# A separate PE-transpose path for the last FFN tile's hidden activations, plus reordered waits in the scatter

A Trainium2 kernel in raw Bass, reviewed for correctness before it was run.

## The reference

~~~python
import numpy as np
import jax
import jax.numpy as jnp
def _softmax(x, axis=-1):
    return jax.nn.softmax(x, axis=axis)
def _gelu(x):
    return jax.nn.gelu(x, approximate=True)
def _silu(x):
    return jax.nn.silu(x)
def _sigmoid(x):
    return jax.nn.sigmoid(x)
def _layernorm(x, axis=-1, eps=1e-05):
    m = jnp.mean(x, axis=axis, keepdims=True)
    v = jnp.var(x, axis=axis, keepdims=True)
    return (x - m) / jnp.sqrt(v + eps)
def _scatter_add(tgt, idx, src, axis=0):
    return tgt.at[idx].add(src)
def _segment_sum(src, seg, n):
    return jax.ops.segment_sum(src, seg, n)
kernel_name = 'mk_xattn_ffn_d1_seqx_r4_268c5f'
def setup_inputs(seed: int=0):
    np.random.seed(seed)
    _w = jnp.asarray
    def _rec_inputs():
        import jax
        import jax.numpy as jnp
        _rk = jax.random.key(seed)
        x = -0.0002928 + 1 * jax.random.normal(jax.random.fold_in(_rk, 1), (2, 1024, 256), jnp.float32)
        _lenS = 1024 - jax.random.randint(jax.random.fold_in(_rk, 7), (2,), 0, max(1, 1024 // 4) + 1, jnp.int32)
        _lenS2 = 77 - jax.random.randint(jax.random.fold_in(_rk, 8), (2,), 0, max(1, 77 // 4) + 1, jnp.int32)
        _ctx_1024P = jax.random.normal(jax.random.fold_in(_rk, 11), (2, 16, 256), jnp.float32)
        _ctx_1024c = jax.random.dirichlet(jax.random.fold_in(_rk, 511), 0.3 * jnp.ones((16,), jnp.float32), (2, 77))
        _ctx_1024t = jnp.einsum('bsk,bkd->bsd', _ctx_1024c, _ctx_1024P)
        _ctx_1024t = _ctx_1024t * jax.lax.rsqrt(jnp.mean(jnp.square(_ctx_1024t)) + 1e-12) * 0.953939
        ctx_1024 = -1.39393e-06 + 0.999914 * (_ctx_1024t + 0.3 * jax.random.normal(jax.random.fold_in(_rk, 611), (2, 77, 256), jnp.float32))
        _validS = jnp.arange(1024)[None, :] < _lenS[:, None]
        _validS2 = jnp.arange(77)[None, :] < _lenS2[:, None]
        _causal = jnp.tril(jnp.ones((1024, 1024), dtype=bool))
        mask_BxSxS2_bk1 = jnp.broadcast_to(_validS2[:, None, :], (2, 1024, 77))
        return (x, ctx_1024, mask_BxSxS2_bk1)
    x, ctx_1024, mask_BxSxS2_bk1 = _rec_inputs()
    def _L0_xattn_setup():
        import jax, jax.numpy as jnp
        import numpy as np
        DIM = 256
        HEADS = 16
        DIM_HEAD = 64
        INNER = HEADS * DIM_HEAD
        B, N = (2, 512)
        key = jax.random.key(seed)
        ks = jax.random.split(key, 8)
        q = jax.random.normal(ks[0], (B, N, DIM), dtype=jnp.float32)
        k = jax.random.normal(ks[1], (B, N, DIM), dtype=jnp.float32)
        v = jax.random.normal(ks[2], (B, N, DIM), dtype=jnp.float32)
        causal = jnp.triu(jnp.ones((N, N), dtype=jnp.bool_), k=1)
        mask = jnp.broadcast_to(causal, (B, N, N))
        s = 0.02
        Wq = jax.random.normal(ks[3], (DIM, INNER), dtype=jnp.float32) * s
        Wk = jax.random.normal(ks[4], (DIM, INNER), dtype=jnp.float32) * s
        Wv = jax.random.normal(ks[5], (DIM, INNER), dtype=jnp.float32) * s
        Wo = jax.random.normal(ks[6], (INNER, DIM), dtype=jnp.float32) * s
        bo = jnp.zeros((DIM,), dtype=jnp.float32)
        return {'q': q, 'k': k, 'v': v, 'mask': mask, 'Wq': Wq, 'Wk': Wk, 'Wv': Wv, 'Wo': Wo, 'bo': bo}
    _L0_xattn_all = _L0_xattn_setup()
    _L0_xattn_in = {k: v for k, v in _L0_xattn_all.items() if k in ('Wq', 'Wk', 'Wv', 'Wo', 'bo')}
    del _L0_xattn_all
    def _L0_ffn_setup():
        import jax, jax.numpy as jnp
        import numpy as np
        TOP_K = 2
        ROUTE_SCALE = 1.0
        EPS = 1e-20
        key = jax.random.key(seed)
        ks = jax.random.split(key, 8)
        dim, hid, E, X = (256, 704, 8, 1)
        std = 0.02
        x = jax.random.normal(ks[0], (2, 512, dim), dtype=jnp.float32)
        w1 = jax.random.normal(ks[1], (E, hid, dim), dtype=jnp.float32) * std
        w2 = jax.random.normal(ks[2], (E, dim, hid), dtype=jnp.float32) * std
        w3 = jax.random.normal(ks[3], (E, hid, dim), dtype=jnp.float32) * std
        new_w1 = jax.random.normal(ks[4], (X, hid, dim), dtype=jnp.float32) * std
        new_w2 = jnp.zeros((X, dim, hid), dtype=jnp.float32)
        new_w3 = jax.random.normal(ks[5], (X, hid, dim), dtype=jnp.float32) * std
        gate_weight = jax.random.normal(ks[6], (E, dim), dtype=jnp.float32) * std
        new_gate_weight = jax.random.normal(ks[7], (X, dim), dtype=jnp.float32) * std
        gate_bias = jnp.zeros((X,), dtype=jnp.float32)
        return dict(x=x, w1=w1, w2=w2, w3=w3, new_w1=new_w1, new_w2=new_w2, new_w3=new_w3, gate_weight=gate_weight, new_gate_weight=new_gate_weight, gate_bias=gate_bias)
    _L0_ffn_all = _L0_ffn_setup()
    _L0_ffn_in = {k: v for k, v in _L0_ffn_all.items() if k in ('w1', 'w2', 'w3', 'new_w1', 'new_w2', 'new_w3', 'gate_weight', 'new_gate_weight', 'gate_bias')}
    del _L0_ffn_all
    return {'x': x, 'ctx_1024': ctx_1024, 'mask_BxSxS2_bk1': mask_BxSxS2_bk1, 'L0_xattn_Wq': _L0_xattn_in['Wq'], 'L0_xattn_Wk': _L0_xattn_in['Wk'], 'L0_xattn_Wv': _L0_xattn_in['Wv'], 'L0_xattn_Wo': _L0_xattn_in['Wo'], 'L0_xattn_bo': _L0_xattn_in['bo'], 'L0_ffn_w1': _L0_ffn_in['w1'], 'L0_ffn_w2': _L0_ffn_in['w2'], 'L0_ffn_w3': _L0_ffn_in['w3'], 'L0_ffn_new_w1': _L0_ffn_in['new_w1'], 'L0_ffn_new_w2': _L0_ffn_in['new_w2'], 'L0_ffn_new_w3': _L0_ffn_in['new_w3'], 'L0_ffn_gate_weight': _L0_ffn_in['gate_weight'], 'L0_ffn_new_gate_weight': _L0_ffn_in['new_gate_weight'], 'L0_ffn_gate_bias': _L0_ffn_in['gate_bias']}
def reference(x, ctx_1024, mask_BxSxS2_bk1, L0_xattn_Wq, L0_xattn_Wk, L0_xattn_Wv, L0_xattn_Wo, L0_xattn_bo, L0_ffn_w1, L0_ffn_w2, L0_ffn_w3, L0_ffn_new_w1, L0_ffn_new_w2, L0_ffn_new_w3, L0_ffn_gate_weight, L0_ffn_new_gate_weight, L0_ffn_gate_bias):
    import jax
    import jax.numpy as jnp
    def _L0_xattn_ref(q, k, v, mask, Wq, Wk, Wv, Wo, bo):
        import jax, jax.numpy as jnp
        import numpy as np
        DIM = 256
        HEADS = 16
        DIM_HEAD = 64
        INNER = HEADS * DIM_HEAD
        B, N = (2, 512)
        h, d = (HEADS, DIM_HEAD)
        scale = d ** (-0.5)
        b, n, _ = q.shape
        def heads_split(x):
            return x.reshape(b, -1, h, d).transpose(0, 2, 1, 3)
        qh = heads_split(q @ Wq)
        kh = heads_split(k @ Wk)
        vh = heads_split(v @ Wv)
        dots = jnp.einsum('bhid,bhjd->bhij', qh, kh) * scale
        mask_value = -jnp.finfo(dots.dtype).max
        dots = jnp.where(mask[:, None, :, :], mask_value, dots)
        attn = jax.nn.softmax(dots, axis=-1)
        out = jnp.einsum('bhij,bhjd->bhid', attn, vh)
        out = out.transpose(0, 2, 1, 3).reshape(b, n, h * d)
        out = out @ Wo + bo
        return out
    def _L0_ffn_ref(x, w1, w2, w3, new_w1, new_w2, new_w3, gate_weight, new_gate_weight, gate_bias):
        import jax, jax.numpy as jnp
        import numpy as np
        TOP_K = 2
        ROUTE_SCALE = 1.0
        EPS = 1e-20
        bs, slen, dim = x.shape
        x_flat = x.reshape(-1, dim)
        ew1 = jnp.concatenate([w1, new_w1], axis=0)
        ew2 = jnp.concatenate([w2, new_w2], axis=0)
        ew3 = jnp.concatenate([w3, new_w3], axis=0)
        gate = jnp.concatenate([gate_weight, new_gate_weight], axis=0)
        e_orig = w1.shape[0]
        e_tot = gate.shape[0]
        bias = jnp.concatenate([jnp.zeros((e_orig,), x.dtype), gate_bias])
        scores = jax.nn.sigmoid((x_flat @ gate.T + bias).astype(jnp.float32))
        top_scores, selected = jax.lax.top_k(scores, TOP_K)
        top_scores = top_scores / (jnp.sum(top_scores, axis=-1, keepdims=True) + EPS)
        top_scores = top_scores * ROUTE_SCALE
        onehot = jax.nn.one_hot(selected, e_tot, dtype=jnp.float32)
        cw = jnp.einsum('tk,tke->te', top_scores, onehot)
        out = jnp.zeros_like(x_flat)
        for e in range(e_tot):
            h = jax.nn.silu(x_flat @ ew1[e].T) * (x_flat @ ew3[e].T)
            out = out + cw[:, e:e + 1] * (h @ ew2[e].T)
        return out.reshape(bs, slen, dim)
    x = x + _L0_xattn_ref(_layernorm(x, axis=-1), ctx_1024, ctx_1024, mask_BxSxS2_bk1, L0_xattn_Wq, L0_xattn_Wk, L0_xattn_Wv, L0_xattn_Wo, L0_xattn_bo)
    x = x + _L0_ffn_ref(_layernorm(x, axis=-1), L0_ffn_w1, L0_ffn_w2, L0_ffn_w3, L0_ffn_new_w1, L0_ffn_new_w2, L0_ffn_new_w3, L0_ffn_gate_weight, L0_ffn_new_gate_weight, L0_ffn_gate_bias)
    return x
_drawn_inputs = setup_inputs
def setup_inputs(seed=0):
    import zlib
    import numpy as np
    out = dict(_drawn_inputs(seed))
    spreads = {'L0_xattn_bo': (0.0, 0.1), 'L0_ffn_new_w2': (0.0, 0.273)}
    factors = {'L0_xattn_Wq': 6.908,
     'L0_xattn_Wk': 6.908,
     'L0_ffn_w1': 2.95,
     'L0_ffn_w2': 2.789,
     'L0_ffn_w3': 2.767}
    for name, (base, spread) in spreads.items():
        noise = np.random.default_rng([zlib.crc32(name.encode()), seed]).standard_normal(out[name].shape)
        drawn = base * np.exp(spread * noise) if base else spread * noise
        out[name] = jnp.asarray(drawn.astype(out[name].dtype))
    for name, factor in factors.items():
        out[name] = (out[name] * factor).astype(out[name].dtype)
    return out
~~~

## The kernel before

This version passed the check below.

Parts that the change does not touch are left out, as marked.

~~~python
from contextlib import ExitStack
import itertools
import numpy as np
import concourse.bass as bass
from concourse import mybir
F32, F16, BF16 = mybir.dt.float32, mybir.dt.float16, mybir.dt.bfloat16
I32, U32, U8 = mybir.dt.int32, mybir.dt.uint32, mybir.dt.uint8
ALU = mybir.AluOpType
ACT = mybir.ActivationFunctionType
AX = mybir.AxisListType
P = 128
B, N, D = 2, 1024, 256
T = B * N
J = 77
HEADS, DH = 16, 64
INNER = HEADS * DH
HJ = HEADS * J
HJP = 1280
NCH = HJP // P
PAIRS = HEADS // 2
PJ = 2 * J
KD = D // P
E9 = 9
HID = 704
HC = 6
HB = 2 * HID // P
HCUT = HID // P * P
NT = T // P
TPB = NT // B
NF = (2 * T - E9) // P + E9
TR = T + 2 * P
W13C = KD * 2 * HID
WC = W13C + HC * D
EARLY = 7
SLOTS = 3
# ... lines 36 to 38 left out
FAR = 65536.0
QC = WC // 4
SC_H = [6, 6, 4]
LN_EPS = 1e-5
SP_P, SP_B, SP_W = 1024.0, 64.0, 64.0
MASKED = -3.0e38
Z_ONE = 16.635532
C_ID, C_TRI, C_IOTA, C_LT, C_TOK, C_P = 0, 128, 256, 384, 465, 481
C_ALL = 483
def at_least(eng, sem, n):
    if n > 0:
        eng.wait_ge(sem, n)
def build(nc, x, ctxT, mask, wq, wk, wv, wo, bo, wt, gate, gbias, consts, out):
    with ExitStack() as ctx:
        def sb(name, shape, dt):
            return ctx.enter_context(nc.sbuf_tensor(name, shape, dt))
        def sem(name):
            return ctx.enter_context(nc.semaphore(name))
# ... lines 57 to 59 left out
        xn2_rows = nc.dram_tensor("xn2_rows", [TR, D], F32, kind="Internal").ap()
# ... lines 61 to 80 left out
        WORK = 37328
        work = sb("work", [P, WORK], mybir.dt.uint8)
        ps = ctx.enter_context(nc.psum_tensor("ps", [P, 8, 512], F32))
# ... lines 84 to 90 left out
        LATE = EARLY * 2 * WC
# ... lines 92 to 124 left out
        ROUTE = o
        xbuf, o = view(work, o, [2, D], F32)
        xnb, o = view(work, o, [2, D], F32)
        ROUTE_MID = o
        ebuf0, o = view(work, o, [HJP], F32)
        ROUTE_END = o
# ... lines 131 to 185 left out
        R = {}
# ... lines 187 to 204 left out
        assert max(o, o2) <= ROUTE_END, (o, o2, ROUTE_END)
        con_in, bc_in, ctx_in, mask_in = (sem(n) for n in ("con_in", "bc_in", "ctx_in", "mask_in"))
        wk_in, wq_in, wv_in = sems("wk_in", 2), sems("wq_in", 4), sems("wv_in", 2)
        wo_in, xall_in, half_mm = sems("wo_in", 2), sems("xall_in", 3), sem("half_mm")
        setup = sem("setup")
        cpy = sem("cpy")
        mask_ok = sem("mask_ok")
        stats1, stat1_ok, rstd1 = sem("stats1"), sem("stat1_ok"), sem("rstd1")
        vz_ok, kv_mm, k_ok = (sem(n) for n in ("vz_ok", "kv_mm", "k_ok"))
        v_half = sems("v_half", 2)
        a_mm, a_hi_ok, a_lo_ok = sem("a_mm"), sem("a_hi_ok"), sem("a_lo_ok")
        b_mm, b_hi_ok, b_lo_ok = sem("b_mm"), sem("b_hi_ok"), sem("b_lo_ok")
        w_in = sems("w_in", SLOTS)
        w_sc_ok, w_hi_ok, w_lo_ok = sem("w_sc_ok"), sem("w_hi_ok"), sem("w_lo_ok")
        x_in, xr_in = sems("x_in", 2), sems("xr_in", 2)
        x1_out, xn2_out, xn2_late = sems("x1_out", 2), sems("xn2_out", 2), sems("xn2_late", 2)
        xn_ok, xt_mm, xh_ok, xl_ok, sc_mm = (sem(n) for n in ("xn_ok", "xt_mm", "xh_ok", "xl_ok", "sc_mm"))
        max_ok, sub_ok, exp_ok, sum_ok, rec_ok, norm_ok = (sem(n) for n in (
            "max_ok", "sub_ok", "exp_ok", "sum_ok", "rec_ok", "norm_ok"))
        pt_mm, ph_ok, pl_ok, out_mm, xb_ok, x1_ok = (sem(n) for n in ("pt_mm", "ph_ok", "pl_ok", "out_mm", "xb_ok", "x1_ok"))
        st_ok, mv_ok, ve_ok, rstd_ok, xn2_ok = (sem(n) for n in ("st_ok", "mv_ok", "ve_ok", "rstd_ok", "xn2_ok"))
        xn2t_mm, xn2t_ok, gate_mm, lg_ok = (sem(n) for n in ("xn2t_mm", "xn2t_ok", "gate_mm", "lg_ok"))
        rt = sem("rt")
        cut_ok, max8_ok = sem("cut_ok"), sem("max8_ok")
        x0_mm, x0h_ok, x0l_ok = sem("x0_mm"), sem("x0h_ok"), sem("x0l_ok")
        s16_ok, rank_mm, top_ok, sig_ok, v1_ok, u1_ok, v2_ok, map_mm, idx_ok, eid_ok, tab_ok, held_ok = (sem(n) for n in (
            "s16_ok", "rank_mm", "top_ok", "sig_ok", "v1_ok", "u1_ok", "v2_ok", "map_mm", "idx_ok", "eid_ok", "tab_ok", "held_ok"))
        zero_ok, zero_out, clear = sem("zero_ok"), sem("zero_out"), sem("clear")
        g_in, s_out = sems("g_in", 2), sems("s_out", 2)
        fxh_ok, fxl_ok, w13_mm, silu_ok, h_ok = (sem(n) for n in (
            "fxh_ok", "fxl_ok", "w13_mm", "silu_ok", "h_ok"))
        hh_ok, hl_ok, w2_mm, y_ok = (sem(n) for n in ("hh_ok", "hl_ok", "w2_mm", "y_ok"))
        xt_in, ht_in = sems("xt_in", 2), sems("ht_in", 2)
        xv = x.rearrange("(i p) d -> i p d", p=P)
        LAG_OUT, LAG_X1, LAG_XN2, LAG_G = 2, 3, 4, 5
        W_STEP = 2
        W_PRE = 4
        WARM, WARM_IDS, WARM_OUT = 40, 30, 16
        def on(s, lag):
            return 0 <= s - lag < NT
        def cap(n):
            return min(n, NT)
        F_FIRST, F_LAST = -3, NF + 5
        Y_BANKS = (7, 4)
        def onf(s, lag):
            return 0 <= s - lag < NF
        def turned(eng, t):
            n = t // 2 + (t % 2)
            if t >= 0 and n > 0:
                eng.wait_ge(xt_in[t % 2], 16 * n)
        W_LAST = W_STEP + 2 * EARLY - W_PRE // 2
        def on_w(n):
            return W_STEP <= n < W_LAST
        def w_at(n):
            return W_PRE + 2 * (n - W_STEP)
        def w_place(c):
            if c < W_PRE:
                return 4 * EARLY - W_PRE + c
            return (c - W_PRE + 4) % (4 * EARLY - 4) if c < 4 * EARLY else c
        def w_chunk(c, plane):
            q = w_place(c)
            off = (q // 4) * 2 * WC + plane * WC + (q % 4) * QC
            return w_all[:, off:off + QC]
        def stored(eng, i):
            if i < 0:
                return
            if i < K1:
                eng.wait_ge(xn2_out[i % 2], 16 * (i // 2 + 1))
            else:
                eng.wait_ge(xn2_late[i % 2], 16 * ((i - K1) // 2 + 1))
        def head_col(h):
            return (h % 2 * PAIRS + h // 2) * J
        def chunk_heads(c, r):
            base = r * PAIRS * J
            lo, hi = max(c * P - base, 0), min((c + 1) * P - base, PAIRS * J)
            return range(lo // J, (hi - 1) // J + 1) if lo < hi else range(0)
        def b_bank(k):
            return ps[:, B_BANKS[k], :].rearrange("p (b d) -> p b d", b=B)
        K_BANKS, A_BANKS, V_BANKS = (4, 5, 6, 7), (0, 1, 2, 3), (4, 5, 6)
        B_CHUNKS, B_BANKS = (0, 5, 1, 6, 2, 8, 3, 7, 4, 9), (3, 4, 5, 6, 3, 4, 3, 4, 5, 6)
        RANK_BANK, ID_BANK, CW_BANK, X0_BANK = (0, 5), (1, 6), 5, 4
        WARM_BANK, WARM_LATE = 5, 2
        X_CUTS = (0, 2, 4, NT)
        S_CUTS = (0, 2, 4, 8, 12, NT)
        def rank_of(ph):
            n = (K1 if ph == 0 else NT) + 1
            return ps[:, RANK_BANK[ph], 0:n * E9].rearrange("p (i e) -> p i e", e=E9)
        def map_of(ph):
# ... lines 293 to 297 left out
        def _(sp):
# ... lines 299 to 310 left out
            for g in range(4):
# ... lines 312 to 315 left out
                if g == 1:
                    sp.dma_start(con[:], consts).then_inc(con_in, 16)
                    load_wv(0)
            load_wv(1)
# ... lines 320 to 348 left out
            def store_xn2(i):
                sp.wait_ge(xn2_ok, i + 1)
                landed = xn2_out[i % 2] if i < K1 else xn2_late[i % 2]
                sp.dma_start(xn2_rows[i * P:(i + 1) * P, :], xn2b[:, i % 2]).then_inc(landed, 16)
            def step(n):
                if on(n, -2) and n >= 0:
                    load_x(n + 2)
                if on(n, LAG_X1 + 1):
# ... lines 357 to 360 left out
                    load_xr(n - 1)
                if n == 1:
                    load_w(W_PRE - 1)
                if W_STEP <= n + 1 < W_LAST:
                    load_w(w_at(n + 1))
                    load_w(w_at(n + 1) + 1)
                if n == W_LAST:
                    load_w(4 * EARLY)
                    load_w(4 * EARLY + 1)
                if n == W_LAST + 1:
                    load_w(4 * EARLY + 2)
            for n in range(NT + 1):
                step(n)
            store_x1(NT - 3)
            store_xn2(NT - 4)
            store_x1(NT - 2)
            store_xn2(NT - 3)
            load_w(4 * EARLY + 3)
            store_x1(NT - 1)
            store_xn2(NT - 2)
            def turn_hidden(t):
                at_least(sp, w2_mm, t - 1)
                sp.wait_ge(hl_ok, t + 1)
                sp.dma_start_transpose(out=ht[:, t % 2], in_=hs[:, t % 2]).then_inc(ht_in[t % 2], 16)
            def turn_tokens(t):
                at_least(sp, w13_mm, 4 * (t - 1))
                sp.wait_ge(fxl_ok, t)
                sp.dma_start_transpose(out=xt[:, t % 2], in_=xs[:, t % 2]).then_inc(xt_in[t % 2], 16)
            def fstep(n):
                if n == -1:
                    sp.wait_ge(out_mm, NT)
                if n == 1:
                    sp.wait_ge(x1_ok, NT)
                    for k in range(2):
                        sp.wait_ge(x1_out[k], 16 * NT // 2)
                if onf(n, 1):
                    turn_hidden(n - 1)
                if onf(n, -2) and n > -2:
                    turn_tokens(n + 2)
                if n == -1:
                    store_xn2(NT - 1)
                    load_w(4 * E9 - 4)
                    load_w(4 * E9 - 3)
# ... lines 404 to 409 left out
            for k in range(2):
                sp.wait_ge(s_out[k], 16 * (NF // 2))
        @block.tensor
        def _(pe):
            def head_values(w, m, bank):
# ... lines 415 to 418 left out
            def key_side(m):
                pe.wait_ge(k_ok, PAIRS if m >= 2 else m + 1)
                pe.wait_ge(wq_in[m // 2], 16)
                at_least(pe, a_lo_ok, 2 * m - 2)
# ... lines 423 to 441 left out
            def make_b(g):
# ... lines 443 to 449 left out
                for i in range(len(even)):
                    end = i == len(even) - 1
                    mm = b_product(*even[i], start=(i == 0), stop=(end and not rest))
                    if end:
                        mm.then_inc(half_mm if rest else b_mm, 1)
                    mm = b_product(*odd[i], start=(i == 0), stop=end)
                    if end:
# ... lines 457 to 634 left out
            drain()
            def weights(off, n):
                return w_all[:, bass.ds(off, n)]
            def up(t, wbase, after_gates):
                if t == 0:
                    pe.wait_ge(x0l_ok, 1)
                else:
                    turned(pe, t)
                half = HID // 2
                for c in range(4):
                    if c < 2:
                        at_least(pe, silu_ok, 2 * t + (c - 1))
                    else:
                        at_least(pe, h_ok, 2 * t + (c - 3))
                    for k in range(KD):
                        for n, (block, pl) in enumerate(((k, 0), (KD + k, 0), (k, 1))):
                            off = pl * WC + k * 2 * HID + c * half
                            mm = pe.matmul(ps[:, c, 0:half], xt[:, t % 2, block, :], weights(wbase + off, half),
                                           start=(k == 0 and n == 0), stop=(k == KD - 1 and n == 2))
                    mm.then_inc(w13_mm, 1)
                    if c == 1:
                        after_gates()
            def down(t, wbase):
                at_least(pe, y_ok, t - 1)
                pe.wait_ge(ht_in[t % 2], (t // 2) * 16 + 16)
                for c in range(HC):
                    terms = ((c, 0), (HC + c, 0), (c, 1)) if c < HC - 1 else ((c, 0), (c, 1))
                    for n, (block, pl) in enumerate(terms):
                        mm = pe.matmul(ps[:, Y_BANKS[t % 2], 0:D], ht[:, t % 2, block, :],
                                       weights(wbase + (pl * WC + W13C + c * D), D),
                                       start=(c == 0 and n == 0), stop=(c == HC - 1 and n == 1))
                mm.then_inc(w2_mm, 1)
            def expert(t):
                pe.wait_ge(eid_ok, 1 if t < NF1 else 2)
                return pe.value_load(eid[0:1, t:t + 1], min_val=0, max_val=E9 - 1)
            eids = {0: expert(0)}
            def next_expert(t):
                if t < NF:
                    eids[t] = expert(t)
            pe.wait_ge(w_lo_ok, 4 * EARLY)
            for s in range(NF + 2):
                if s < NF:
                    if s < 8:
                        pe.wait_ge(w_lo_ok, eids[s] * 4 + 4)
                    elif s == 8:
                        pe.wait_ge(w_lo_ok, 4 * E9)
                    up(s, eids[s] * (2 * WC), lambda: next_expert(s + 1))
                if s == 0:
                    gate_turn(NT - 1)
                    gate_logits(NT - 1)
                if s == 2:
                    pe.wait_ge(lg_ok, NT)
                    first_weights()
                if s == 3:
                    ranks(1)
                if s == 10:
                    second_map()
                if s >= 2:
                    down(s - 2, eids.pop(s - 2) * (2 * WC))
        @block.scalar
        def _(act):
            def a_high(h):
                act.wait_ge(a_mm, h + 1)
                act.activation(a_hi[:, :, :, head_col(h):head_col(h) + J],
                               ps[:, A_BANKS[h % 4], 0:KD * B * J].rearrange("p (k b j) -> p k b j", k=KD, b=B),
                               ACT.Copy).then_inc(a_hi_ok, 1)
            def v_even(m):
                rows, j0 = slice(0, DH), head_col(2 * m)
                act.wait_ge(kv_mm, PAIRS + m + 1)
                act.activation(vz[rows, m % 3, :, j0:j0 + J],
                               ps[rows, V_BANKS[m % 3], 0:B * J].rearrange("p (b j) -> p b j", b=B),
                               ACT.Copy).then_inc(v_half[0], 1)
            for m in range(PAIRS):
                act.wait_ge(kv_mm, m + 1)
                act.activation(kt[:, m, :], ps[:, K_BANKS[m % 4], 0:B * J], ACT.Copy).then_inc(k_ok, 1)
            def b_high(g):
                act.wait_ge(b_mm, 2 * g + 2)
                for k in (2 * g, 2 * g + 1):
                    act.activation(b_hi[:, :, B_CHUNKS[k], :], b_bank(k), ACT.Copy, scale=SP_B).then_inc(b_hi_ok, 1)
            def normalise(i):
                at_least(act, x_in[i % 2], (i // 2) * 16)
                at_least(act, xt_mm, i - 1)
                act.wait_ge(rstd1, 4 * sum(i >= c for c in S_CUTS[:-1]))
                src = x_all[:, i] if i < 2 else xbuf[:, i % 2]
                act.activation(xnb[:, i % 2], src, ACT.Identity, bias=nmr_all[:, i:i + 1],
                               scale=rstd_all[:, i:i + 1]).then_inc(xn_ok, 1)
            def w_high(c):
                act.wait_ge(w_in[c % SLOTS], c // SLOTS * 16 + 16)
                act.activation(stage[:, c % SLOTS, :], stage[:, c % SLOTS, :], ACT.Copy, scale=SP_W).then_inc(w_sc_ok, 1)
                act.wait_ge(w_sc_ok, c + 1)
                act.activation(w_chunk(c, 0), stage[:, c % SLOTS, :], ACT.Copy).then_inc(w_hi_ok, 1)
            def w_direct(c):
                act.wait_ge(w_in[c % SLOTS], c // SLOTS * 16 + 16)
                act.activation(w_chunk(c, 0), stage[:, c % SLOTS, :], ACT.Copy, scale=SP_W).then_inc(w_hi_ok, 1)
            def x_high(i):
                act.wait_ge(xt_mm, i + 1)
                at_least(act, sc_mm, 3 * (i - 1))
                act.activation(x_h[:, i % 2], ps[:, 7, 0:D].rearrange("p (k t) -> p k t", k=KD), ACT.Copy).then_inc(xh_ok, 1)
            def exp(i):
                act.wait_ge(sub_ok, 3 * i + 3)
                act.activation(ebuf[i % 2][:, 0:HJ], ebuf[i % 2][:, 0:HJ], ACT.Exp, scale=DH ** -0.5).then_inc(exp_ok, 1)
            def p_high(i):
                at_least(act, out_mm, i)
                for g, (c0, c1) in enumerate(((0, 4), (4, 8), (8, 10))):
                    act.wait_ge(pt_mm, 3 * i + g + 1)
                    act.activation(pt_h[:, c0:c1, :], ps[:, 3 + g, 0:(c1 - c0) * P].rearrange("p (c t) -> p c t", t=P),
                                   ACT.Copy, scale=SP_P).then_inc(ph_ok, 1)
            def gate_copy(i):
                act.wait_ge(xn2t_mm, i + 1)
                at_least(act, gate_mm, i)
                act.activation(xn2t, ps[:, 7, 0:D].rearrange("p (k t) -> p k t", k=KD), ACT.Copy).then_inc(xn2t_ok, 1)
            def sigmoids():
                act.wait_ge(top_ok, NT)
                act.activation(R["sgm"], top_val[:, 0:2 * NT].rearrange("p (i k) -> p k i", k=2), ACT.Sigmoid).then_inc(sig_ok, 1)
            def step(n):
# ... lines 750 to 774 left out
                if n == W_STEP + (4 * EARLY - 4 - W_PRE) // 2:
                    act.wait_ge(stat1_ok, len(S_CUTS) - 1)
                if n == NT - 1:
                    gate_copy(n - LAG_G)
# ... lines 779 to 789 left out
            def first_high():
                act.wait_ge(x0_mm, 1)
                act.activation(xt[:, 0, 0:KD, :], ps[:, X0_BANK, 0:D].rearrange("p (k t) -> p k t", k=KD),
                               ACT.Copy).then_inc(x0h_ok, 1)
            def key_pair(m):
                a_high(2 * m)
# ... lines 796 to 815 left out
            w_direct(4 * EARLY)
            p_high(NT - 1)
            gate_copy(NT + 1 - LAG_G)
            w_direct(4 * EARLY + 1)
            first_high()
            gate_copy(NT - 3)
            w_direct(4 * EARLY + 2)
            def fx_high(t):
                turned(act, t - 2)
                act.wait_ge(g_in[t % 2], (t // 2) * 16 + 16)
                act.activation(xs[:, t % 2, 0:D], xg[:, t % 2], ACT.Copy).then_inc(fxh_ok, 1)
            def silu(t):
                at_least(act, hl_ok, t - 1)
                for c in range(2):
                    act.wait_ge(w13_mm, 4 * t + c + 1)
                    act.activation(sg[:, t % 2, c * HID // 2:(c + 1) * HID // 2], ps[:, c, 0:HID // 2], ACT.Silu,
                                   scale=1.0 / SP_W).then_inc(silu_ok, 1)
            def h_high(t):
                at_least(act, ht_in[t % 2], (t // 2) * 16)
                act.wait_ge(h_ok, 2 * t + 2)
                act.activation(hs[:, t % 2, 0:HID], sg[:, t % 2], ACT.Copy).then_inc(hh_ok, 1)
            def weigh(t):
                act.wait_ge(w2_mm, t + 1)
                at_least(act, s_out[t % 2], (t // 2) * 16)
                act.activation(yb[:, t % 2], ps[:, Y_BANKS[t % 2], 0:D], ACT.Copy, scale=cw_all[:, t:t + 1]).then_inc(y_ok, 1)
            def fstep(n):
                if onf(n, 1):
                    h_high(n - 1)
                if onf(n, -2) and n > -2:
                    fx_high(n + 2)
                if n == -1:
                    gate_copy(NT - 2)
                    w_direct(4 * EARLY + 3)
                    act.wait_ge(out_mm, NT)
                if n == 4:
                    w_direct(4 * E9 - 1)
                if n == 1:
                    sigmoids()
                if onf(n, 0):
                    silu(n)
                if n == 0:
                    gate_copy(NT - 1)
                if n == 3:
                    act.wait_ge(tab_ok, 1)
                    for k in range(2):
                        act.wait_ge(x1_out[k], 16 * NT // 2)
                    stored(act, NT - 2)
                    stored(act, NT - 1)
                if n == NF1 + 3:
                    act.wait_ge(tab_ok, 2)
                if onf(n, 3):
                    weigh(n - 3)
                if n == 2:
                    act.wait_ge(map_mm, 2)
# ... lines 870 to 873 left out
            for n in range(F_FIRST, F_LAST):
                fstep(n)
        @block.vector
        def _(dve):
            dve.memset(onesb[:], 1.0)
# ... lines 879 to 888 left out
            def b_low(g):
                for k in (2 * g, 2 * g + 1):
                    c = B_CHUNKS[k]
                    dve.wait_ge(b_hi_ok, k + 1)
                    dve.scalar_tensor_tensor(out=b_lo[:, :, c, :], in0=b_bank(k), scalar=SP_B, in1=b_hi[:, :, c, :],
                                             op0=ALU.mult, op1=ALU.subtract).then_inc(b_lo_ok, 1)
            def stats1_of(i0, i1):
                for i in range(i0, i1):
# ... lines 897 to 902 left out
            def a_low(m):
                for h in (2 * m, 2 * m + 1):
                    dve.wait_ge(a_hi_ok, h + 1)
                    src = ps[:, A_BANKS[h % 4], 0:KD * B * J].rearrange("p (k b j) -> p k b j", k=KD, b=B)
                    cols = slice(head_col(h), head_col(h) + J)
                    dve.tensor_tensor(a_lo[:, :, :, cols], src, a_hi[:, :, :, cols], ALU.subtract).then_inc(a_lo_ok, 1)
            dve.wait_ge(xall_in[0], 16)
            stats1_of(0, 2)
            aggregate1(0)
            def x_low(i):
                dve.wait_ge(xh_ok, i + 1)
                dve.tensor_tensor(x_l[:, i % 2], ps[:, 7, 0:D].rearrange("p (k t) -> p k t", k=KD), x_h[:, i % 2],
                                  ALU.subtract).then_inc(xl_ok, 1)
            def score_banks():
                h0 = 0
# ... lines 918 to 920 left out
            def maxima(i):
                for c, (h0, nh, src) in enumerate(score_banks()):
                    dve.wait_ge(sc_mm, 3 * i + (c + 1))
                    dve.tensor_reduce(mx[:, i % 2, h0:h0 + nh], src, AX.X, ALU.max).then_inc(max_ok, 1)
            def shift(i):
                at_least(dve, pt_mm, 3 * (i - 1))
                for c, (h0, nh, src) in enumerate(score_banks()):
                    dve.wait_ge(max_ok, 3 * i + (c + 1))
                    dve.tensor_tensor(ebuf[i % 2][:, h0 * J:(h0 + nh) * J].rearrange("p (h j) -> p h j", j=J), src,
                                      mx[:, i % 2, h0:h0 + nh].unsqueeze(2).to_broadcast([P, nh, J]),
                                      ALU.subtract).then_inc(sub_ok, 1)
            def sums(i):
                dve.wait_ge(exp_ok, i + 1)
# ... lines 934 to 938 left out
            def p_low(i):
                for g, (c0, c1) in enumerate(((0, 4), (4, 8), (8, 10))):
                    dve.wait_ge(ph_ok, 3 * i + g + 1)
                    dve.scalar_tensor_tensor(out=pt_l[:, c0:c1, :],
                                             in0=ps[:, 3 + g, 0:(c1 - c0) * P].rearrange("p (c t) -> p c t", t=P),
                                             scalar=SP_P, in1=pt_h[:, c0:c1, :], op0=ALU.mult,
                                             op1=ALU.subtract).then_inc(pl_ok, 1)
            def residual(i):
                dve.wait_ge(out_mm, i + 1)
# ... lines 948 to 969 left out
            def pick(i):
                val, idx = top_val[:, 2 * i:2 * i + 8], top_idx[:, 2 * i:2 * i + 8]
                dve.wait_ge(lg_ok, i + 1)
                dve.tensor_scalar(lg[:, i, :], lg[:, i, :], Z_ONE, None, ALU.min).then_inc(cut_ok, 1)
                dve.wait_ge(cut_ok, i + 1)
                at_least(dve, top_ok, i)
# ... lines 976 to 978 left out
            def w_rest(c):
                dve.wait_ge(w_lo_ok, c)
                dve.wait_ge(w_hi_ok, c + 1)
                dve.scalar_tensor_tensor(out=w_chunk(c, 1), in0=stage[:, c % SLOTS, :], scalar=SP_W, in1=w_chunk(c, 0),
                                         op0=ALU.mult, op1=ALU.subtract).then_inc(w_lo_ok, 1)
            count = [0]
            def link(ins):
# ... lines 986 to 992 left out
            def experts_of(ph):
# ... lines 994 to 996 left out
                idx = top_idx[:, 0:2 * NT].rearrange("p (i k) -> p k i", k=2)[:, :, lo:hi]
                dve.wait_ge(top_ok, hi)
                for k in range(2):
                    ins = dve.tensor_tensor(oh[:, k], by_expert(con[:, C_IOTA:C_IOTA + E9], n),
                                            idx[:, k].unsqueeze(2).to_broadcast([P, n, E9]), ALU.is_equal)
                link(ins)
                dve.tensor_tensor(s16[:, 0:hi, :], r["oh"][:, 0, 0:hi], r["oh"][:, 1, 0:hi], ALU.add).then_inc(s16_ok, 1)
            def tiles_of(total):
                link(total)
# ... lines 1006 to 1046 left out
            def rows_of(ph):
                lo, n = (0, NF1) if ph == 0 else (NF1, NF2)
                tab = map_of(ph)
                dve.wait_ge(map_mm, 1 if ph == 0 else 3)
                for odd in range(2):
                    ins = dve.tensor_scalar(r["pad"][:, odd:n:2], tab[0][:, odd:n:2], 0.0, con[:, C_P + odd:C_P + odd + 1],
# ... lines 1053 to 1058 left out
                link(dve.tensor_reduce(r["ef"][:, 0:n], r["ecmp"][:, 0:n], AX.X, ALU.add))
                dve.tensor_scalar(eid[:, lo:lo + n], r["ef"][:, 0:n], float(E9 - 1), None, ALU.min).then_inc(eid_ok, 1)
            def held_of(ph):
                lo, n = (0, NF1) if ph == 0 else (NF1, NF2)
                dve.wait_ge(eid_ok, ph + 1)
                link(dve.tensor_tensor(r["ef"][:, 0:n - 1], eid[:, lo + 1:lo + n], eid[:, lo:lo + n - 1], ALU.not_equal))
                dve.tensor_scalar(held[:, lo + 1:lo + n], r["ef"][:, 0:n - 1], 16.0, None, ALU.mult).then_inc(held_ok, 1)
            def shares():
                v1, v2 = r["val"][:, 0], r["val"][:, 1]
# ... lines 1068 to 1074 left out
            def tile_weights(ph):
                lo, n = (0, NF1) if ph == 0 else (NF1, NF2)
                tab = map_of(ph)
                dve.wait_ge(map_mm, 2 if ph == 0 else 3)
                link(dve.tensor_copy(r["cws"][:, 0:n], tab[1]))
                link(dve.tensor_tensor(r["cws"][:, 0:n], tab[2], r["cws"][:, 0:n], ALU.add))
                dve.tensor_scalar(cw_all[:, lo:lo + n], r["cws"][:, 0:n], 1.0 / SP_W, None, ALU.mult).then_inc(tab_ok, 1)
            def second_counts():
                rank = rank_of(1)
# ... lines 1084 to 1143 left out
            def first_low():
                dve.wait_ge(x0h_ok, 1)
                dve.tensor_tensor(xt[:, 0, KD:2 * KD, :], ps[:, X0_BANK, 0:D].rearrange("p (k t) -> p k t", k=KD),
                                  xt[:, 0, 0:KD, :], ALU.subtract).then_inc(x0l_ok, 1)
            def drain():
                dve.wait_ge(xt_mm, NT)
# ... lines 1150 to 1196 left out
                step(n)
            drain()
            def first_shares():
                shares()
                link(tile_value(r["u1"][:, :, :, 1, :], ueq1, 1, K1, NF1))
                tile_value(r["u1"][:, :, :, 2, :], ueq1, 2, K1, NF1).then_inc(u1_ok, 1)
            def fx_low(t):
                dve.wait_ge(fxh_ok, t)
                dve.tensor_tensor(xs[:, t % 2, D:2 * D], xg[:, t % 2], xs[:, t % 2, 0:D], ALU.subtract).then_inc(fxl_ok, 1)
            def hidden(t):
                for c in range(2):
                    cols = slice(c * HID // 2, (c + 1) * HID // 2)
                    dve.wait_ge(silu_ok, 2 * t + c + 1)
                    dve.wait_ge(w13_mm, 4 * t + c + 3)
                    dve.scalar_tensor_tensor(out=sg[:, t % 2, cols], in0=ps[:, 2 + c, 0:HID // 2], scalar=1.0 / SP_W,
                                             in1=sg[:, t % 2, cols], op0=ALU.mult, op1=ALU.mult).then_inc(h_ok, 1)
            def h_low(t):
                dve.wait_ge(hh_ok, t + 1)
                dve.tensor_tensor(hs[:, t % 2, HID:HC * P], sg[:, t % 2, HCUT:HID], hs[:, t % 2, HCUT:HID], ALU.subtract)
                dve.tensor_tensor(hs[:, t % 2, HC * P:HB * P], sg[:, t % 2, 0:HCUT], hs[:, t % 2, 0:HCUT],
                                  ALU.subtract).then_inc(hl_ok, 1)
            def fstep(n):
                if onf(n, 1):
                    h_low(n - 1)
                if n == 3:
                    tile_weights(0)
                if onf(n, -2) and n > -2:
                    fx_low(n + 2)
                if n == -1:
                    w_rest(4 * EARLY + 2)
                    normalise2(NT - 1)
                    logits(NT - 2)
                    pick(NT - 2)
                    w_rest(4 * EARLY + 3)
                if n == 4:
                    w_rest(4 * E9 - 1)
                if onf(n, 0):
                    hidden(n)
                if n == 0:
                    logits(NT - 1)
                    pick(NT - 1)
                    experts_of(1)
                if n == 1:
                    first_shares()
# ... lines 1241 to 1270 left out
        def _(pool):
            def rstd_first(g):
                i = slice(*S_CUTS[g:g + 2])
                pool.wait_ge(stat1_ok, g + 1)
                pool.tensor_scalar(rstd_all[:, i], mv_all[:, i, 1], LN_EPS, None, ALU.add).then_inc(rstd1, 1)
                pool.tensor_scalar(nmr_all[:, i], mv_all[:, i, 0], -1.0, None, ALU.mult).then_inc(rstd1, 1)
                pool.wait_ge(rstd1, 4 * g + 2)
                pool.tensor_tensor(rstd_all[:, i], rstd_all[:, i], mhalf[:, i], ALU.pow).then_inc(rstd1, 1)
# ... lines 1279 to 1283 left out
            pool.tensor_copy(trib[:], con[:, C_TRI:C_TRI + P])
            pool.tensor_copy(iota16[:], con[:, C_IOTA:C_IOTA + P]).then_inc(setup, 1)
            pool.wait_ge(cpy, 1)
            rstd_first(0)
            pool.wait_ge(mask_in, 16)
            pool.tensor_scalar(maskb, mask8, MASKED, None, ALU.mult).then_inc(mask_ok, 1)
            rstd_first(1)
            def w_low(c):
                pool.wait_ge(w_hi_ok, c + 1)
                pool.tensor_tensor(w_chunk(c, 1), stage[:, c % SLOTS, :], w_chunk(c, 0), ALU.subtract).then_inc(w_lo_ok, 1)
            def norm(i):
                pool.wait_ge(rec_ok, i + 1)
# ... lines 1296 to 1330 left out
            pool.wait_ge(idx_ok, 1)
            pool.wait_ge(zero_out, 64)
            pool.wait_ge(pt_mm, 3 * NT)
            stored(pool, K1 - 2)
            stored(pool, K1 - 1)
            def gather(t):
                at_least(pool, g_in[t % 2], (t // 2) * 16)
                if t == 2:
                    pool.wait_ge(x0_mm, 1)
                at_least(pool, fxl_ok, t - 2)
                pool.indirect_dma_start(out=xg[:, t % 2], out_offset=None, in_=xn2_rows[0:K1 * P, :] if t < NF1 else xn2_rows,
                                        in_offset=bass.IndirectOffsetOnAxis(ap=idx_all[:, t:t + 1], axis=0)
                                        ).then_inc(g_in[t % 2], 16)
            def held_by(t):
                if t < 3 or t == NF1 or t >= NF:
                    return None
                pool.wait_ge(held_ok, 1 if t < NF1 else 2)
                return pool.value_load(held[0:1, t:t + 1], min_val=0, max_val=16)
            def scatter(t, more):
                landed = (t + 1) // 2 * 16
                at_least(pool, s_out[t % 2], (t // 2) * 16)
                pool.wait_ge(y_ok, t + 1)
                if more is None:
                    at_least(pool, s_out[1 - t % 2], landed)
                else:
                    pool.wait_ge(s_out[1 - t % 2], more + (landed - 16))
                    pool.sem_inc(clear, 1)
                pool.indirect_dma_start(out=acc, out_offset=bass.IndirectOffsetOnAxis(ap=idx_all[:, t:t + 1], axis=0),
                                        in_=yb[:, t % 2], in_offset=None, compute_op=ALU.add).then_inc(s_out[t % 2], 16)
            more = {}
            def fstep(n):
                if n == 4:
                    for k in range(2):
                        pool.wait_ge(x1_out[k], 16 * NT // 2)
                if onf(n, 4):
                    scatter(n - 4, more.pop(n - 4, None))
                    more[n - 3] = held_by(n - 3)
                if n + 3 == NF1:
                    pool.wait_ge(idx_ok, 2)
                    stored(pool, NT - 2)
                    stored(pool, NT - 1)
                if n == -1:
                    rstd(NT - 2)
                    rstd(NT - 1)
                if onf(n, -3):
                    gather(n + 3)
            for n in range(F_FIRST, F_LAST):
                fstep(n)
def shape_constants():
    c = np.zeros((P, C_ALL), np.float32)
    p = np.arange(P)
    c[:, C_ID:C_ID + P] = np.eye(P)
    c[:, C_TRI:C_TRI + P] = p[:, None] < p[None, :]
    c[:, C_IOTA:C_IOTA + P] = p[None, :]
    c[:, C_LT:C_LT + E9 * E9] = (np.arange(E9)[None, :] <= np.arange(E9)[:, None]).reshape(-1)
    c[:, C_TOK:C_TOK + NT] = np.arange(NT)[None, :] * P + p[:, None] - T
    c[:, C_P] = p
    c[:, C_P + 1] = p + P
    return c
def kernel(**inputs):
# ... lines 1391 to 1395 left out
    w3 = np.concatenate([a["L0_ffn_w3"], a["L0_ffn_new_w3"]])
    w13 = np.concatenate([w1, w3], axis=1).reshape(E9, 2 * HID, KD, P).transpose(0, 3, 2, 1).reshape(E9, P, W13C)
    w2t = np.concatenate([w2.transpose(0, 2, 1), w2.transpose(0, 2, 1)[:, HCUT:HID]], axis=1)
    w2t = w2t.reshape(E9, HC, P, D).transpose(0, 2, 1, 3).reshape(E9, P, HC * D)
    arrays = {
        "x": a["x"].reshape(T, D),
# ... lines 1402 to 1415 left out
    for name, v in arrays.items():
        v = np.ascontiguousarray(v)
        ins["in_" + name] = v
        args.append(nc.dram_tensor("in_" + name, v.shape, mybir.dt.from_np(v.dtype), kind="ExternalInput").ap())
    out = nc.dram_tensor("out_rows", (TR, D), F32, kind="ExternalOutput").ap()
# ... lines 1421 to 1424 left out
~~~

## The change

The last FFN tile has nothing left to overlap with, so the DMA transpose of its hidden activations is exposed latency. The change turns that tile on the tensor engine instead. `end_turn` transposes the fp32 `sg` blocks into two free PSUM banks, and the scalar and vector engines split each block into high and low halves directly in `ht`. The low half of the short sixth block goes into the spent `xt` slot. The scatter also does its ordering waits before it waits for `y_ok`, so less work remains once the result is ready.

~~~diff
--- before.py
+++ after.py
@@ -234,8 +234,9 @@
         fxh_ok, fxl_ok, w13_mm, silu_ok, h_ok = (sem(n) for n in (
             "fxh_ok", "fxl_ok", "w13_mm", "silu_ok", "h_ok"))
         hh_ok, hl_ok, w2_mm, y_ok = (sem(n) for n in ("hh_ok", "hl_ok", "w2_mm", "y_ok"))
         xt_in, ht_in = sems("xt_in", 2), sems("ht_in", 2)
+        end_mm, endh_ok, endl_ok = sem("end_mm"), sem("endh_ok"), sem("endl_ok")
         xv = x.rearrange("(i p) d -> i p d", p=P)
         LAG_OUT, LAG_X1, LAG_XN2, LAG_G = 2, 3, 4, 5
         W_STEP = 2
         W_PRE = 4
@@ -244,9 +245,10 @@
             return 0 <= s - lag < NT
         def cap(n):
             return min(n, NT)
         F_FIRST, F_LAST = -3, NF + 5
-        Y_BANKS = (7, 4)
+        Y_BANKS, END_BANKS, T_END = (7, 4), (5, 6), NF - 1
+        end_lo = xt[:, T_END % 2, 0, :]
         def onf(s, lag):
             return 0 <= s - lag < NF
         def turned(eng, t):
             n = t // 2 + (t % 2)
@@ -378,8 +380,10 @@
             load_w(4 * EARLY + 3)
             store_x1(NT - 1)
             store_xn2(NT - 2)
             def turn_hidden(t):
+                if t == T_END:
+                    return
                 at_least(sp, w2_mm, t - 1)
                 sp.wait_ge(hl_ok, t + 1)
                 sp.dma_start_transpose(out=ht[:, t % 2], in_=hs[:, t % 2]).then_inc(ht_in[t % 2], 16)
             def turn_tokens(t):
@@ -655,16 +659,30 @@
                     if c == 1:
                         after_gates()
             def down(t, wbase):
                 at_least(pe, y_ok, t - 1)
-                pe.wait_ge(ht_in[t % 2], (t // 2) * 16 + 16)
+                if t == T_END:
+                    pe.wait_ge(endh_ok, 3)
+                    pe.wait_ge(endl_ok, 2)
+                else:
+                    pe.wait_ge(ht_in[t % 2], (t // 2) * 16 + 16)
                 for c in range(HC):
                     terms = ((c, 0), (HC + c, 0), (c, 1)) if c < HC - 1 else ((c, 0), (c, 1))
+                    if t == T_END and c == HC - 1:
+                        terms = ((c, 0), (None, 0), (c, 1))
                     for n, (block, pl) in enumerate(terms):
-                        mm = pe.matmul(ps[:, Y_BANKS[t % 2], 0:D], ht[:, t % 2, block, :],
-                                       weights(wbase + (pl * WC + W13C + c * D), D),
-                                       start=(c == 0 and n == 0), stop=(c == HC - 1 and n == 1))
+                        lhs = end_lo if block is None else ht[:, t % 2, block, :]
+                        mm = pe.matmul(ps[:, Y_BANKS[t % 2], 0:D], lhs, weights(wbase + (pl * WC + W13C + c * D), D),
+                                       start=(c == 0 and n == 0), stop=(c == HC - 1 and n == len(terms) - 1))
                 mm.then_inc(w2_mm, 1)
+            def end_turn():
+                for g, blocks in enumerate((range(4), range(4, HC))):
+                    pe.wait_ge(h_ok, 2 * T_END + 1 + g)
+                    for c in blocks:
+                        w = min(P, HID - c * P)
+                        mm = pe.transpose(ps[0:w, END_BANKS[g], (c % 4) * P:(c % 4 + 1) * P],
+                                          sg[:, T_END % 2, c * P:c * P + w], con[:, C_ID:C_ID + P])
+                    mm.then_inc(end_mm, 1)
             def expert(t):
                 pe.wait_ge(eid_ok, 1 if t < NF1 else 2)
                 return pe.value_load(eid[0:1, t:t + 1], min_val=0, max_val=E9 - 1)
             eids = {0: expert(0)}
@@ -690,8 +708,10 @@
                 if s == 10:
                     second_map()
                 if s >= 2:
                     down(s - 2, eids.pop(s - 2) * (2 * WC))
+                if s == T_END:
+                    end_turn()
         @block.scalar
         def _(act):
             def a_high(h):
                 act.wait_ge(a_mm, h + 1)
@@ -833,13 +853,26 @@
             def h_high(t):
                 at_least(act, ht_in[t % 2], (t // 2) * 16)
                 act.wait_ge(h_ok, 2 * t + 2)
                 act.activation(hs[:, t % 2, 0:HID], sg[:, t % 2], ACT.Copy).then_inc(hh_ok, 1)
+            def end_high(g):
+                act.wait_ge(end_mm, g + 1)
+                src = ps[:, END_BANKS[g], :].rearrange("p (c t) -> p c t", t=P)
+                if g == 0:
+                    act.activation(ht[:, T_END % 2, 0:4, :], src, ACT.Copy).then_inc(endh_ok, 1)
+                else:
+                    act.activation(ht[:, T_END % 2, 4, :], src[:, 0, :], ACT.Copy).then_inc(endh_ok, 1)
+                    act.activation(ht[0:P // 2, T_END % 2, 5, :], src[0:P // 2, 1, :], ACT.Copy).then_inc(endh_ok, 1)
             def weigh(t):
                 act.wait_ge(w2_mm, t + 1)
                 at_least(act, s_out[t % 2], (t // 2) * 16)
                 act.activation(yb[:, t % 2], ps[:, Y_BANKS[t % 2], 0:D], ACT.Copy, scale=cw_all[:, t:t + 1]).then_inc(y_ok, 1)
             def fstep(n):
+                if n == T_END + 1:
+                    weigh(n - 3)
+                    for g in range(2):
+                        end_high(g)
+                    return
                 if onf(n, 1):
                     h_high(n - 1)
                 if onf(n, -2) and n > -2:
                     fx_high(n + 2)
@@ -1214,9 +1247,27 @@
                 dve.wait_ge(hh_ok, t + 1)
                 dve.tensor_tensor(hs[:, t % 2, HID:HC * P], sg[:, t % 2, HCUT:HID], hs[:, t % 2, HCUT:HID], ALU.subtract)
                 dve.tensor_tensor(hs[:, t % 2, HC * P:HB * P], sg[:, t % 2, 0:HCUT], hs[:, t % 2, 0:HCUT],
                                   ALU.subtract).then_inc(hl_ok, 1)
+            def end_low(g):
+                src = ps[:, END_BANKS[g], :].rearrange("p (c t) -> p c t", t=P)
+                hi = ht[:, T_END % 2]
+                if g == 0:
+                    dve.wait_ge(end_mm, 1)
+                    dve.memset(hi[P // 2:P, 5, :], 0.0)
+                    dve.memset(end_lo[P // 2:P, :], 0.0)
+                    dve.wait_ge(endh_ok, 1)
+                    dve.tensor_tensor(hi[:, HC:HC + 4, :], src, hi[:, 0:4, :], ALU.subtract).then_inc(endl_ok, 1)
+                else:
+                    dve.wait_ge(endh_ok, 2)
+                    dve.tensor_tensor(hi[:, HC + 4, :], src[:, 0, :], hi[:, 4, :], ALU.subtract)
+                    dve.wait_ge(endh_ok, 3)
+                    dve.tensor_tensor(end_lo[0:P // 2, :], src[0:P // 2, 1, :], hi[0:P // 2, 5, :], ALU.subtract).then_inc(endl_ok, 1)
             def fstep(n):
+                if n == T_END + 1:
+                    for g in range(2):
+                        end_low(g)
+                    return
                 if onf(n, 1):
                     h_low(n - 1)
                 if n == 3:
                     tile_weights(0)
@@ -1348,14 +1399,14 @@
                 return pool.value_load(held[0:1, t:t + 1], min_val=0, max_val=16)
             def scatter(t, more):
                 landed = (t + 1) // 2 * 16
                 at_least(pool, s_out[t % 2], (t // 2) * 16)
-                pool.wait_ge(y_ok, t + 1)
                 if more is None:
                     at_least(pool, s_out[1 - t % 2], landed)
                 else:
                     pool.wait_ge(s_out[1 - t % 2], more + (landed - 16))
                     pool.sem_inc(clear, 1)
+                pool.wait_ge(y_ok, t + 1)
                 pool.indirect_dma_start(out=acc, out_offset=bass.IndirectOffsetOnAxis(ap=idx_all[:, t:t + 1], axis=0),
                                         in_=yb[:, t % 2], in_offset=None, compute_op=ALU.add).then_inc(s_out[t % 2], 16)
             more = {}
             def fstep(n):
~~~

## The check

The check is the build for the chip, then a run in the instruction-level simulator with its race detector on. The run must end, and the outputs must be finite and agree with the reference within bounds. The ways it can end:

A. it passes
B. a data race: two accesses to the same memory (SBUF, PSUM or DRAM) that nothing orders, a PSUM bank conflict among them
C. a semaphore race: a wait that different increments can meet, or an increment or clear that is not ordered with a wait and can change what the wait sees
D. deadlock or hang: instructions wait on each other for ever, whether the build finds the cycle, the simulator stops, or the run times out
E. NaN or inf turns up in an output or on the way
F. wrong values: finite, but they differ from the reference by more than the check allows
G. a read of memory that was never written or still holds another tile's data, or an access out of bounds
H. the build refuses the kernel: no space, an operand or instruction that the hardware rules do not allow, or a check of the builder such as low-precision accumulation
I. the chip stops the program with an error

## The review, before the run

Numbers: NF = 4087//128 + 9 = 40, so T_END = 39 with parity 1. The Y bank for tile 39 is 4 and the end banks are 5 and 6. HID = 704, HC = 6, HB = 11.

**`sg`, DVE to PE (least trusted).** `hidden(39)` writes `sg[:, 1]` in place in two halves. Its `cols = slice(c * HID // 2, (c + 1) * HID // 2)` gives 0:352 and then 352:704. Each half adds one to `h_ok`, which goes from 78 to 79 to 80.

`end_turn` splits at block 4 instead, because four 128-column blocks fill a bank. For g = 0 it waits `pe.wait_ge(h_ok, 2 * T_END + 1 + g)`, which is 79, and then transposes blocks 0 to 3, columns 0:512. Only columns 0:352 are final at 79. Block 2 (256:384) reads 32 columns of the second half, and block 3 (384:512) lies wholly inside it. Columns 352:512 still have a DVE write outstanding.

Nothing else closes this gap:
- `up(39)` waits on `h_ok` only to 78.
- `down(37)` waits on `y_ok` 36 and `ht_in[1]` 304, both about earlier tiles.
- The second `hidden` half waits for `w13_mm` 160, which PE posts before `end_turn`. It therefore has no order against the transposes in either direction.
- The wait for 80 comes only at g = 1, after the four reads were issued.

`down(37)` has 17 matmuls between `up(39)` and `end_turn`, so DVE would usually finish first and the values may come out right. That is timing, not a semaphore. If PE wins, it transposes bare silu values.

**PSUM bank 6, ACT against DVE.** The second `end_high(1)` copy reads `src[0:P // 2, 1, :]`. After `endh_ok` 2, DVE may read `src[:, 0, :]` of the same bank. The wait for `endh_ok` 3 comes only before the next subtraction. The Trainium skill's PSUM page counts simultaneous reads by two engines in one bank and quadrant as a collision, even at disjoint columns. DVE's 512-column subtraction on bank 5 probably delays it past the ACT copy, but no semaphore requires that.

**Checked and found safe.**
- Banks 5 and 6: the last earlier users are rank, map and weight reads. Their DVE reads precede `hidden(39)` in program order, so `h_ok` 79 covers them.
- `ht[:, 1]`: its last reader, `down(37)`, precedes `end_turn` on PE. ACT and DVE write only after `end_mm`.
- `end_lo` is `xt[:, 1, 0, :]`. `up(39)` is its last reader and no tile 41 exists; the DVE writes follow `end_mm` 1.
- Counts: `end_mm` 2 matches the wait in `end_high(1)`, and `endh_ok` 3 and `endl_ok` 2 match the waits in `down(39)`.
- `ht_in[1]` loses one increment, but only `down(39)` cared.
- Early returns at n = 40: ACT still does `weigh(37)`, and tiles 38 and 39 follow at n = 41 and 42. The visible DVE work at n = 40 was only `h_low(39)`.
- No cycle: `weigh(37)` needs `down(37)`, which PE issues before `end_turn`. `down(38)` needs `turn_hidden(38)` from step 39.
- Bank 4: `down(39)` waits for `y_ok` 38, which is `weigh(37)`.
- Layout: lows of blocks 0 to 4 go to blocks 6 to 10, within HB = 11. Block 5 has 64 real rows, and both it and `end_lo` get zeroed lower halves, so the duplicated W2 rows add nothing.
- `stop` moves to the last of three terms through `len(terms) - 1`.
- Transposes: c = 5 writes 64 partitions, and only those are read.
- Scatter: all the same waits still precede the DMA.

Chances: A 9%, B 82%, C 2%, D 1%, E 0.5%, F 3%, G 1%, H 1%, I 0.5%.

Forecast: B.

## The result

The version failed with a data race.

~~~text
RaceCondition: Single-core race (core 0)
READ(work) without proper synchronization with prior op WRITE(work) which is Activation instruction #414, but this READ is only synchronized with Activation instructions through #413.
Prior Instruction I-12523 : ACT Activation wait:S[w13_mm]>=158 out=[dt.float32@work_set+2592:[[9332, 128], [1, 352]]] in=[dt.float32@ps_set+512:[[4096, 128], [1, 352]], 0, 0.015625, 0] func=ActivationFunctionType.Silu  update:S[silu_ok]++1
Current Instruction I-11279 :  PE Matmult out=[dt.float32@ps_set+2816:[[4096, 128], [1, 128]]] in=[dt.float32@con_set:[[483, 128], [1, 128]], dt.float32@work_set+2496:[[9332, 128], [1, 128]]] start_tensor_calc=True stop_tensor_calc=True is_transpose=True tile_size=(128, 128) tile_position=(0, 0) 
~~~

## The repair

A later version passed the same check. Against the failing version:

~~~diff
--- before.py
+++ after.py
@@ -669,20 +669,20 @@
                     terms = ((c, 0), (HC + c, 0), (c, 1)) if c < HC - 1 else ((c, 0), (c, 1))
                     if t == T_END and c == HC - 1:
                         terms = ((c, 0), (None, 0), (c, 1))
                     for n, (block, pl) in enumerate(terms):
                         lhs = end_lo if block is None else ht[:, t % 2, block, :]
                         mm = pe.matmul(ps[:, Y_BANKS[t % 2], 0:D], lhs, weights(wbase + (pl * WC + W13C + c * D), D),
                                        start=(c == 0 and n == 0), stop=(c == HC - 1 and n == len(terms) - 1))
                 mm.then_inc(w2_mm, 1)
             def end_turn():
+                pe.wait_ge(h_ok, 2 * NF)
                 for g, blocks in enumerate((range(4), range(4, HC))):
-                    pe.wait_ge(h_ok, 2 * T_END + 1 + g)
                     for c in blocks:
                         w = min(P, HID - c * P)
                         mm = pe.transpose(ps[0:w, END_BANKS[g], (c % 4) * P:(c % 4 + 1) * P],
                                           sg[:, T_END % 2, c * P:c * P + w], con[:, C_ID:C_ID + P])
                     mm.then_inc(end_mm, 1)
             def expert(t):
                 pe.wait_ge(eid_ok, 1 if t < NF1 else 2)
                 return pe.value_load(eid[0:1, t:t + 1], min_val=0, max_val=E9 - 1)
             eids = {0: expert(0)}
@@ -1252,21 +1252,20 @@
                 src = ps[:, END_BANKS[g], :].rearrange("p (c t) -> p c t", t=P)
                 hi = ht[:, T_END % 2]
                 if g == 0:
                     dve.wait_ge(end_mm, 1)
                     dve.memset(hi[P // 2:P, 5, :], 0.0)
                     dve.memset(end_lo[P // 2:P, :], 0.0)
                     dve.wait_ge(endh_ok, 1)
                     dve.tensor_tensor(hi[:, HC:HC + 4, :], src, hi[:, 0:4, :], ALU.subtract).then_inc(endl_ok, 1)
                 else:
-                    dve.wait_ge(endh_ok, 2)
+                    dve.wait_ge(endh_ok, 3)
                     dve.tensor_tensor(hi[:, HC + 4, :], src[:, 0, :], hi[:, 4, :], ALU.subtract)
-                    dve.wait_ge(endh_ok, 3)
                     dve.tensor_tensor(end_lo[0:P // 2, :], src[0:P // 2, 1, :], hi[0:P // 2, 5, :], ALU.subtract).then_inc(endl_ok, 1)
             def fstep(n):
                 if n == T_END + 1:
                     for g in range(2):
                         end_low(g)
                     return
                 if onf(n, 1):
                     h_low(n - 1)
                 if n == 3:
~~~

## Which parts matter

Each of these was run through the same check:

- only the part of the repair at lines 678 to 679 (from `for g, blocks in enumerate((range(4), range(4, HC))):`) of the failing version: failed with a data race ("PsumBankConflict: PSUM bank conflict (core 0): DVE READ(ps) and the earlier Activation READ(ps) both use PSUM bank 6, partitions 0-31, and nothing orders them: the earlier instruction is Activation instruction #419 and engine DVE is only synchronized with Activation instructions through #418. Two engines may not access one 2048-byte PSUM bank within the same 32-partition quadrant at the same time, reads included and whether or not their bytes overlap (here partitions 0-63 on Activation and 0-127 on DVE): the bank is one single-ported RAM per partition an")
- only the part of the repair at lines 1261 to 1263 (from `dve.wait_ge(endh_ok, 2)`) of the failing version: failed with a data race, as before

## Why

**The reported race.** `hidden` and `silu` work on `sg` in two halves of 352 columns (`HID // 2`). `end_turn` cuts it at 512 columns: its first group is `range(4)`, four blocks of 128. The wait before that group is `pe.wait_ge(h_ok, 2 * T_END + 1 + g)`. With NF = 40, T_END = 39 and g = 0, it asks for 79, which covers only the first half of tile 39. Columns 352:512 belong to the second half.

The message fits this exactly:
- The prior write waits for `w13_mm` 158. `silu` waits for `4 * t + c + 1`, and 4·39 + 1 + 1 = 158, so it is tile 39's second half.
- That write starts at `work_set+2592`, so `sg[:, 1]` starts at 2592 − 352 = 2240.
- The transpose reads from 2496 = 2240 + 256, which is block 2, columns 256:384.
- Its output is at 2816 = 5·512 + 256, block 2's place in bank 5.
- Read and write overlap in columns 352:384. Blocks 0 and 1 end at column 256 and are safe, so block 2 is the first to fail.

The last Activation instruction known to PE follows too. `h_ok` 79 is posted after DVE waited for `silu_ok` 79, the first silu half, which is #413. The second half is #414. PE's own waits on `silu_ok` in `up(39)` stop at 78.

**The second fault, behind it.** `end_high(1)` reads bank 6 twice on ACT: block 4, posting `endh_ok` 2, then block 5, posting 3. `end_low(1)` read bank 6 on DVE after `dve.wait_ge(endh_ok, 2)`, while ACT's second read could still be running. The columns differ, but both reads touch partitions 0-63 of the same bank. Counting on from #414 with `weigh(36)`, `weigh(37)` and the three copies gives #417, #418 and #419, if the omitted lines of `fstep` add none there. That agrees with the message of the partial run: DVE synchronized through #418, conflict with #419 on partitions 0-63.

**What each part of the repair does.**
- `pe.wait_ge(h_ok, 2 * NF)` asks for 80 before any transpose. That is posted by the second half of `hidden(39)`, which itself waited for `silu_ok` 80. It orders both the ACT write and the DVE in-place write before the reads. Run alone, this part got past the `sg` report and failed on bank 6.
- Raising the wait to `endh_ok` 3 before the first bank-6 subtraction orders both ACT reads before both DVE reads, so the later wait for 3 is redundant. Run alone, this part failed with a data race as before.

Both parts are therefore needed. Each adds a real ordering and does not merely silence the check. The rest of the change was left as it was and passed: the reordered scatter waits, the memsets, the `END_BANKS` choice and the early returns.

**Not settled.** The run stopped at the first report, so nothing shows whether the `sg` values would have been wrong in the simulated timing. Nor is the DVE write of columns 352:512 reported separately; the code shows it is equally unordered. Keeping the wait for 79 ahead of blocks 0 and 1 alone, and waiting for 80 before block 2, would also fit the column bounds (not run).

## On a chip

Both faults could do harm on a chip. The Trainium skill's page "Trainium Architecture — The Big Picture" calls unsynchronized access to the same memory by independent engines a real hazard, so PE could transpose unfinished `sg` columns; the skill's page "PSUM — Partial Sum Buffer" says that two engines reading one bank and quadrant at once raise an error and mostly get wrong data. Whether either overlap would occur depends on timing, which no run above shows.

## The review in hindsight

The forecast was right. The deciding step compared the two cuts of `sg`: halves at 352 against a first group ending at 512, with a wait for only 79. The review also named the bank-6 overlap, which the partial run then confirmed.

One real flaw is that the review followed only DVE's in-place write. "If PE wins, it transposes bare silu values" assumes that ACT's silu of the second half has already landed. The tool reported exactly that ACT write as unordered. The list under "Nothing else closes this gap" never checks `silu_ok`. `dve.wait_ge(silu_ok, 2 * t + c + 1)` gives 79 for the first half, and `up(39)` waits to 78 at most, so nothing tells PE of increment 80 before the first four transposes. PE could have read what tile 37 left in `sg[:, 1]`.

The remark on bank 5's subtraction delaying DVE was rightly not taken as an ordering.

## What to carry to other kernels

When a consumer is added that cuts a buffer into pieces different from the producer's, write down both sets of column bounds and, for each consumer piece, the last producer piece it touches; the wait must cover that one. Follow the semaphore back through every engine that writes the buffer, since an in-place update has an earlier writer that may be just as unordered. When one engine posts an increment between two reads of a PSUM bank, that increment does not order another engine against the second read; where the two engines share a quadrant of the bank, check that their accesses are ordered, even at disjoint columns. After repairing a reported race, keep looking: here a second one stood behind the first.
